# A change to a kernel

A Trainium2 kernel in Tile for eight cores. Each change is traced through the code before it is run; then its result is given, and at the end why.

## The inputs

From the reference program:

~~~python
kernel_name = 'mk_flamingo_gated_d1_seqx_r2_a09311'
~~~

The reference program's inputs, by name, type and shape, before any split over the cores:

~~~text
x: bfloat16 [2, 1024, 2048]
ctx_4096: bfloat16 [2, 2048, 2048]
g_xattn: bfloat16 [1]
g_ffn: bfloat16 [1]
L0_xattn_x1_scale: bfloat16 [1]
L0_xattn_x1_zp: bfloat16 [1]
L0_xattn_x2_scale: bfloat16 [1]
L0_xattn_x2_zp: bfloat16 [1]
L0_ffn_route_w: bfloat16 [8, 2048]
L0_ffn_A: bfloat16 [8, 16, 2048]
L0_ffn_Bw: bfloat16 [8, 2048, 16]
~~~

## The kernel

This version passes the check below.

~~~python
from concourse import bass, mybir
from concourse.libnrt import (
    PhysicalAddress,
    get_dma_mask_from_physical,
    logical_to_physical_core_id,
)
from concourse.masks import make_identity
BF = mybir.dt.bfloat16
F32 = mybir.dt.float32
U8 = mybir.dt.uint8
U32 = mybir.dt.uint32
ALU = mybir.AluOpType
ACTF = mybir.ActivationFunctionType
POOL = mybir.EngineType.Pool
SP = mybir.EngineType.SP
PE = mybir.EngineType.PE
ACT = mybir.EngineType.Activation
DVE = mybir.EngineType.DVE
D = 2048
KT = 16
MT = 4
DH = 1024
HX = 138
EPS = 1e-5
def input_shard_spec():
    return {
        "x": ("core_a", ("core_b", "hbm"), None),
        "ctx_4096": ("core_a", "core_b", "hbm"),
        "L0_ffn_A": (None, None, "hbm"),
        "L0_ffn_route_w": (None, "hbm"),
        "L0_ffn_Bw": (None, "hbm", None),
    }
def _phys(arm, rank):
    base = arm.logical - arm.logical % 8
    return logical_to_physical_core_id(base + rank, arm.node_id_4 & 1, trn_type="TRN2")
def _dst(arm, rank, ap, sem):
    pa = PhysicalAddress.from_phys(_phys(arm, rank))
    return bass.Dst(ap, rid=pa.rid, pnc=pa.pnc, write_sem=sem.sem)
def _mask(arm, rank):
    return get_dma_mask_from_physical(arm.pa.phys, _phys(arm, rank))
ORDER = """
xs:0,1 xs:0,0 scm xs:0,2 scv xs:0,3 cp1:0,A xc:0 cp2:0,A w_a xp1:0,0,V w_r w_ae:A cp1:1,V
w_re:V xp2:0,0,A xp1:0,1,V w_s cp2:1,V xp2:0,1,A xt:0,0 xp1:0,3,V xe:0,0,A xt:0,1 cp1:2,V
w_se p1:0,0 xe:0,1,A xp1:0,2,V cp1:3,A p1:0,1 ldx cp2:2,V xp2:0,2,V xp2:0,3,A p1:0,2 cp2:3,V
xt:0,2 cp1:4,A xt:0,3 cp1:5,V p1:0,3 xe:0,2,V xe:0,3,A cp2:4,V cp1:6,A cp1:7,V
XG:Q0,B0,B1,Q1,Q2,Q3 p1:1,0 p1:1,1 p1:1,2 p1:0,4 cp2:5,V cp2:7,A p1:1,3 xs:1,0 p1:1,4
cp2:6,A xs:1,3 p1:0,5 xs:1,1 p1:1,5 xs:1,2 p1:0,6 ld p1:0,7 xc:1 p1:1,6 p1:1,7 xp1:1,2,A
xp1:1,0,V p1:0,8 xp1:1,1,V p1:0,9 xp1:1,3,A xp2:1,2,V p1:0,10 xp2:1,1,V xp2:1,0,A xt:1,2
xp2:1,3,V xt:1,1 xe:1,2,V p1:0,11 rq:5,A xe:1,1,V xt:1,0 rq:4,V xt:1,3 gm xe:1,0,A p1:1,8
xe:1,3,V XT ga p1:1,9 p1:0,12 rq:6,V p1:1,10 rq:7,V p1:0,13 gv p1:0,14 p1:0,15 p1:1,11
px:0,0 p1:1,12 px:0,1 hi:0,0 p1:1,13 p1:1,14 hi:0,1 pl:0,0 p1:1,15 sq:0,0 pl:0,1 m2:3,2,0
pt:0,0 sq:0,1 px:1,0 pt:0,1 ev:0,0,A px:1,1 m2:2,0,0 m2:2,0,2 ev:0,1,V hi:1,0 ph:0,0 pk1:0
hi:1,1 ph:0,1 pl:1,0 sq:1,0 m2:2,1,0 pl:1,1 sq:1,1 pt:1,0 pk2:0 pt:1,1 ev:1,0,V m2:2,0,4
ev:1,1,A pk1:1 m2:2,0,6 ph:1,0 ph:1,1 m2:3,2,2 m2:2,0,8 pk2:1 XM:H0,H1 sws m2:2,0,10 ro:1
m2:2,0,12 m2:2,0,14 w_b px:2,0 wt:1 m2:3,2,4 w_be:A m2:3,2,6 m2:2,1,2 wc:1 ro:0 m2:2,1,4
hi:2,0 ff:1,0 ff:1,1 sq:2,0 m2:2,1,6 rs:1,1 m2:2,1,8 rs:1,0 m2:2,1,10 pl:2,0 m2:2,1,12
m2:2,1,14 wt:0 pt:2,0 px:2,1 m2:3,0,0 ev:2,0,A wc:0 ff:0,0 m2:3,0,2 rs:0,0 hi:2,1 m2:3,0,4
sq:2,1 m2:3,0,6 pl:2,1 m2:3,1,0 pk1:2 pt:2,1 m2:3,1,2 ev:2,1,V ph:2,0 m2:3,2,8 ff:0,1 ph:2,1
rs:0,1 m2:3,0,8 pk2:2 XM:O1,O0,H2 m2:3,0,10 m2:3,0,12 m2:3,0,14 m2:3,1,4 px:3,0 m2:3,1,6
m2:3,1,8 ro:2 hi:3,0 m2:3,1,10 m2:3,1,12 sq:3,0 m2:3,1,14 m2:3,2,10 m2:3,2,12 px:3,1
m2:3,2,14 wt:2 px:3,2 hi:3,1 pl:3,0 hi:3,2 wc:2 pl:3,1 pt:3,0 sq:3,1 pl:3,2 ff:2,0 sq:3,2
ev:3,0,V pt:3,1 ff:2,1 rs:2,0 ev:3,1,A pt:3,2 ph:3,0 rs:2,1 ev:3,2,A ph:3,1 pk1:3 ph:3,2
pk2:3 XM:O2,H3 ro:3 wt:3 wc:3 ff:3,0 ff:3,1 rs:3,0 rs:3,1 XO:3
"""
def _row0(rank, m):
    a, c, h = rank // 4, rank // 2 % 2, rank % 2
    return a * 1024 + c * 512 + (h * 256, (1 - h) * 256, 128, 384)[m]
def kernel(tc, ins, outs):
    nc = tc.nc
    x = ins["x"][:, :, :].flatten_outer_dims()
    ctx = ins["ctx_4096"][:, :, :].flatten_outer_dims()
    out = outs[0][:, :, :].flatten_outer_dims()
    with (
        tc.sbuf_pool(name="const", bufs=1) as cp,
        tc.sbuf_pool(name="big", bufs=1) as bp,
        tc.sbuf_pool(name="work", bufs=2) as wp,
        tc.psum_pool(name="pmm", bufs=5) as pmm,
        tc.psum_pool(name="ptp", bufs=2) as ptp,
        tc.psum_pool(name="phl", bufs=1) as phl,
    ):
        q2p = [bp.tile([128, 2, DH], BF, name=f"q2_{k}") for k in range(4)]
        cus = [bp.tile([128, 2, DH], U8, name=f"cus{k}") for k in range(2)]
        cur = bp.tile([128, 4, DH], U8, name="cur")
        q2 = [q2p[k // 2][:, k % 2, :] for k in range(8)]
        q2r = bp.tile([128, 8, DH], BF, name="q2r")
        obuf = bp.tile([128, MT, 7, DH], BF, name="obuf")
        rx = bp.tile([128, MT, HX], F32, name="rx")
        rsw = bp.tile([128, 136], F32, name="rsw")
        x_p = [bp.tile([128, D], BF, name=f"x_p{m}") for m in range(2)]
        x_sb = [bp.tile([128, D], BF, name="x_sb0"), x_p[1]]
        q1A = [bp.tile([128, KT, 128], BF, name=f"q1A{m}") for m in range(2)]
        q1R = bp.tile([128, 3, KT, 128], BF, name="q1R")
        xR = bp.tile([128, 3, DH], BF, name="xR")
        xA = bp.tile([128, DH], BF, name="xA")
        hx = [bp.tile([128, HX], F32, name=f"hx{m}") for m in range(MT)]
        res = [bp.tile([128, DH], BF, name=f"res{m}") for m in range(MT)]
        ctx2 = [wp.tile([128, 2, DH], BF, name=f"ctx{k}", tag="r4", bufs=4) for k in range(4)]
        ctx_sb = [ctx2[k // 2][:, k % 2, :] for k in range(8)]
        W = cp.tile([128, 8, 136], BF, name="W")
        BT = cp.tile([128, DH], BF, name="BT")
        a_sb = cp.tile([128, DH], BF, name="a_sb")
        rw_sb = cp.tile([8, DH], BF, name="rw_sb")
        b_sb = cp.tile([128, 8, 128], BF, name="b_sb")
        sc6 = cp.tile([1, 8], BF, name="sc6")
        def load_ctx(k):
            nc.sync.dma_start(out=ctx_sb[k], in_=ctx[k * 128 : (k + 1) * 128, :])
        nc.sync.dma_start(out=x_sb[0][:, 0:DH], in_=x[0:128, 0:DH])
        nc.scalar.dma_start(out=x_sb[0][:, DH:D], in_=x[0:128, DH:D])
        load_ctx(0)
        SCAL = (
            (2, "L0_xattn_x1_scale", nc.scalar),
            (3, "L0_xattn_x1_zp", nc.scalar),
            (0, "L0_xattn_x2_scale", nc.gpsimd),
            (1, "L0_xattn_x2_zp", nc.gpsimd),
            (4, "g_xattn", nc.gpsimd),
            (5, "g_ffn", nc.gpsimd),
        )
        for j, key, eng in SCAL:
            eng.dma_start(out=sc6[:, j : j + 1], in_=ins[key][:].unsqueeze(0))
        pid = nc.sync.partition_id()
        khalf = ((pid // 2) % 2) * DH
        def load_xp(m, dst):
            rows = slice(m * 128, (m + 1) * 128)
            nc.sync.dma_start(out=dst[:, 0:DH], in_=x[rows, bass.ds(khalf, DH)])
            nc.sync.dma_start(out=dst[:, DH:D], in_=x[rows, bass.ds(DH - khalf, DH)])
        load_xp(0, x_p[0])
        nc.sync.dma_start(
            out=a_sb[:], in_=ins["L0_ffn_A"][:, :, :].rearrange("e r d -> (e r) d")
        )
        nc.sync.dma_start(out=rw_sb[:], in_=ins["L0_ffn_route_w"][:, :])
        for k in range(1, 8):
            load_ctx(k)
        def ldx():
            nc.vector.memset(x_p[1][0:1, 0:2], 0.0)
            load_xp(1, x_p[1])
        def ld():
            nc.vector.memset(b_sb[0:1, 0, 0:2], 0.0)
            nc.sync.dma_start(out=xA[:], in_=x[0:128, bass.ds((pid % 2) * DH, DH)])
            nc.sync.dma_start(
                out=b_sb[:],
                in_=ins["L0_ffn_Bw"][:, :, :].rearrange("e (p t) r -> p e (t r)", p=128),
            )
        ones = cp.tile([128, 128], BF, name="ones")
        eps = cp.tile([128, 1], F32, name="eps")
        warm = cp.tile([128, 1], F32, name="warm")
        ident = cp.tile([128, 128], BF, name="ident")
        iota8 = cp.tile([128, 8], F32, name="iota8")
        sc = cp.tile([128, 8], F32, name="sc")
        s2, z2, s1, z1 = (sc[:, j : j + 1] for j in range(4))
        nz1 = cp.tile([128, 1], F32, name="nz1")
        nz2 = cp.tile([128, 1], F32, name="nz2")
        r2 = cp.tile([128, 1], F32, name="r2")
        s1q = cp.tile([128, 1], F32, name="s1q")
        s1e = cp.tile([128, 1], F32, name="s1e")
        g2 = cp.tile([128, 2], F32, name="g2")
        ccf = cp.tile([128, 1], F32, name="ccf")
        SW = cp.tile([128, 136], F32, name="SW")
        SWs = cp.tile([128, 136], F32, name="SWs")
        b2 = cp.tile([128, 8, 8, 16], BF, name="b2")
        make_identity(nc, ident[:])
        nc.gpsimd.iota(
            iota8[:], pattern=[[1, 8]], base=0, channel_multiplier=0,
            allow_small_or_imprecise_dtypes=True,
        )
        pend = {}
        def scm():
            pend["sc"] = phl.tile([128, 8], F32, name="hl")
            nc.tensor.matmul(
                pend["sc"][:, 0:4], lhsT=ones[0:1, :], rhs=sc6[:, 0:4], start=True, stop=True
            )
        def scv():
            nc.vector.tensor_copy(sc[:, 0:4], pend["sc"][:, 0:4])
            nc.vector.reciprocal(r2[:], s2)
            nc.vector.tensor_scalar(nz2[:], z2, -1.0, None, op0=ALU.mult)
            nc.vector.tensor_scalar(nz1[:], z1, -1.0, None, op0=ALU.mult)
            nc.vector.tensor_tensor(s1q[:], s1, s1, op=ALU.mult)
            nc.vector.tensor_scalar(s1e[:], s1q[:], EPS, None, op0=ALU.mult)
        def spin(n):
            wm = phl.tile([128, 128], F32, name="hl")
            for _ in range(n):
                nc.tensor.matmul(wm[:], lhsT=ones[:], rhs=ones[:], start=True, stop=True)
        def gm():
            pend["g"] = phl.tile([128, 8], F32, name="hl")
            nc.tensor.matmul(
                pend["g"][:, 0:2], lhsT=ones[0:1, :], rhs=sc6[:, 4:6], start=True, stop=True
            )
        def ga():
            nc.scalar.activation(g2[:], pend["g"][:, 0:2], ACTF.Tanh)
        def gv():
            nc.vector.scalar_tensor_tensor(
                ccf[:], g2[:, 0:1], s1, s2, op0=ALU.mult, op1=ALU.mult
            )
        cu = [None] * 8
        def cp1(k, eng):
            if k < 4:
                t = wp.tile([128, DH], U8, name="cu8", bufs=4)
                cu[k] = t[:]
            else:
                cu[k] = cus[k // 2 - 2][:, k % 2, :]
            if eng is nc.scalar:
                nc.scalar.activation(
                    cu[k], ctx_sb[k], ACTF.Identity, bias=z2, scale=r2[:]
                )
            else:
                eng.tensor_scalar(
                    cu[k], ctx_sb[k], r2[:], z2, op0=ALU.mult, op1=ALU.add
                )
        def sub(eng, dst, src, z, nz):
            if eng is nc.scalar:
                nc.scalar.activation(dst, src, ACTF.Identity, bias=nz, scale=1.0)
            else:
                eng.tensor_scalar(dst, src, z, None, op0=ALU.subtract)
        def evac(eng, dst, src):
            if eng is nc.scalar:
                nc.scalar.copy(dst, src)
            else:
                eng.tensor_copy(dst, src)
        def cp2(k, eng):
            sub(eng, q2[k], cu[k], z2, nz2[:])
        def rq(k, eng):
            sub(eng, q2r[:, k, :], cur[:, k - 4, :], z2, nz2[:])
        xst, xa, xb = [None] * 2, [None] * 2, [None] * 2
        xu, xq, xtp = [None] * 2, [None] * 2, [[None] * 4 for _ in range(2)]
        def xs(m, c):
            if xst[m] is None:
                xst[m] = wp.tile([128, 4, 6], F32, name="st")
                xu[m] = wp.tile([128, D], U8, name="xu", bufs=1)
                xq[m] = wp.tile([128, D], BF, name="xq", bufs=1)
            nc.vector.bn_stats(xst[m][:, c, :], x_sb[m][:, c * 512 : (c + 1) * 512])
        def xc(m):
            mv = wp.tile([128, 2], F32, name="mv")
            xa[m] = wp.tile([128, 1], F32, name="qa")
            xb[m] = wp.tile([128, 1], F32, name="qb")
            ng = wp.tile([128, 1], F32, name="ng")
            nc.vector.bn_aggr(mv[:], xst[m][:].rearrange("p c s -> p (c s)"))
            nc.scalar.activation(xa[m][:], mv[:, 1:2], ACTF.Sqrt, bias=s1e[:], scale=s1q[:])
            nc.vector.tensor_scalar(ng[:], mv[:, 0:1], -1.0, None, op0=ALU.mult)
            nc.vector.reciprocal(xa[m][:], xa[m][:])
            nc.vector.scalar_tensor_tensor(
                xb[m][:], ng[:], xa[m][:], z1, op0=ALU.mult, op1=ALU.add
            )
        def xp1(m, c, eng):
            sl = slice(c * 512, (c + 1) * 512)
            if eng is nc.scalar:
                nc.scalar.activation(
                    xu[m][:, sl], x_p[m][:, sl], ACTF.Identity, bias=xb[m][:], scale=xa[m][:]
                )
            else:
                eng.tensor_scalar(
                    xu[m][:, sl], x_p[m][:, sl], xa[m][:], xb[m][:], op0=ALU.mult, op1=ALU.add
                )
        def xp2(m, c, eng):
            sl = slice(c * 512, (c + 1) * 512)
            sub(eng, xq[m][:, sl], xu[m][:, sl], z1, nz1[:])
        def xt(m, c):
            xtp[m][c] = ptp.tile([128, 4, 128], BF, name="tp")
            for j in range(4):
                o = c * 512 + j * 128
                nc.tensor.transpose(xtp[m][c][:, j, :], xq[m][:, o : o + 128], ident[:])
        def xe(m, c, eng):
            dst = q1A[m][:, c * 4 : (c + 1) * 4, :]
            if eng is nc.scalar:
                nc.scalar.copy(dst, xtp[m][c][:])
            else:
                nc.vector.tensor_copy(dst, xtp[m][c][:])
        def w_a():
            pend["a"] = ptp.tile([128, 8, 128], BF, name="tp")
            for j in range(8):
                nc.tensor.transpose(
                    pend["a"][:, j, :], a_sb[:, j * 128 : (j + 1) * 128], ident[:]
                )
        def w_ae(eng):
            evac(eng, W[:, :, 0:128], pend["a"][:])
        def w_r():
            pend["r"] = ptp.tile([128, 8, 8], BF, name="tp")
            for kt in range(8):
                nc.tensor.transpose(
                    pend["r"][:, kt, :], rw_sb[:, kt * 128 : (kt + 1) * 128], ident[0:8, 0:8]
                )
        def w_re(eng):
            evac(eng, W[:, :, 128:136], pend["r"][:])
        def w_b():
            pend["b"] = ptp.tile([128, 8, 128], BF, name="tp")
            for j in range(8):
                nc.tensor.transpose(
                    pend["b"][:, j, :], b2[:, j, :, :].rearrange("p e r -> p (e r)"), ident[:]
                )
        def w_be(eng):
            dst = BT[:].rearrange("e (p t) -> e t p", t=8)
            if eng is nc.scalar:
                nc.scalar.copy(dst, pend["b"][:])
            else:
                nc.vector.tensor_copy(dst, pend["b"][:])
        def w_s():
            pend["s"] = phl.tile([128, 136], F32, name="hl")
            for kt in range(8):
                nc.tensor.matmul(
                    pend["s"][:], lhsT=ones[:], rhs=W[:, kt, :], start=(kt == 0), stop=(kt == 7)
                )
        def w_se():
            nc.scalar.copy(SW[:], pend["s"][:])
        def q1(m, k):
            return q1A[0][:, k, :] if m == 0 else q1R[:, m - 1, k, :]
        CH = [[(0, 512), (512, 512)]] * 3 + [[(0, 512), (512, 384), (896, 128)]]
        acc_ps = {}
        def mm(m, n, k):
            o, w = CH[m][n]
            if k == 0:
                acc_ps[m, n] = pmm.tile([128, 512], F32, name="mm")
            rhs = q2[k][:, o : o + w] if k < 8 else q2r[:, k - 8, o : o + w]
            nc.tensor.matmul(
                acc_ps[m, n][:, 0:w], lhsT=q1(m, k), rhs=rhs,
                start=(k == 0), stop=(k == KT - 1),
            )
        def p1(m, k):
            for n in range(2):
                mm(m, n, k)
        def m2(m, n, k):
            mm(m, n, k)
            mm(m, n, k + 1)
        x2 = [None] * MT
        acc = [wp.tile([128, 2, 4], F32, name="acc", bufs=4) for _ in range(MT)]
        hi_t, lo_t, tp_t, xT_t, fp_t = {}, {}, {}, {}, {}
        hlp = [None] * MT
        whT = [None] * MT
        def px(m, n):
            o, w = CH[m][n]
            if x2[m] is None:
                x2[m] = wp.tile([128, DH], F32, name=f"x2_{m}", tag="r4", bufs=4)
            xin = xR[:, m - 1, o : o + w] if m else xA[:, o : o + w]
            nc.vector.scalar_tensor_tensor(
                x2[m][:, o : o + w], acc_ps[m, n][:, 0:w], ccf[:], xin,
                op0=ALU.mult, op1=ALU.add,
            )
        def hi(m, n):
            o, w = CH[m][n]
            hi_t[m, n] = wp.tile([128, 512], BF, name="hi", bufs=3)
            nc.scalar.activation(
                hi_t[m, n][:, 0:w], x2[m][:, o : o + w], ACTF.Copy,
                accum_out=acc[m][:, 0, n : n + 1],
            )
        def sq(m, n):
            o, w = CH[m][n]
            junk = wp.tile([128, 512], BF, name="junk")
            nc.scalar.activation(
                junk[:, 0:w], x2[m][:, o : o + w], ACTF.Square,
                bias=x2[m][:, 0:1], scale=-1.0, accum_out=acc[m][:, 1, n : n + 1],
            )
        def pl(m, n):
            o, w = CH[m][n]
            lo_t[m, n] = wp.tile([128, 512], BF, name="lo", bufs=3)
            nc.vector.tensor_tensor(
                lo_t[m, n][:, 0:w], x2[m][:, o : o + w], hi_t[m, n][:, 0:w], op=ALU.subtract
            )
        def pt(m, n):
            nb = CH[m][n][1] // 128
            tp_t[m, n] = ptp.tile([128, 2, nb, 128], BF, name="tp")
            for h, src in ((0, hi_t[m, n]), (1, lo_t[m, n])):
                for j in range(nb):
                    nc.tensor.transpose(
                        tp_t[m, n][:, h, j, :], src[:, j * 128 : (j + 1) * 128], ident[:]
                    )
        def ev(m, n, eng):
            nb = CH[m][n][1] // 128
            xT_t[m, n] = wp.tile([128, 2, 4, 128], BF, name="x2T", bufs=3)
            evac(eng, xT_t[m, n][:, :, 0:nb, :], tp_t[m, n][:])
        def ph(m, n):
            o, w = CH[m][n]
            nb = w // 128
            if n == 0:
                hlp[m] = phl.tile([128, 136], F32, name="hl")
            for h, w0 in ((0, 0), (1, 128)):
                for j in range(nb):
                    nc.tensor.matmul(
                        hlp[m][:, w0:136], lhsT=xT_t[m, n][:, h, j, :],
                        rhs=W[:, o // 128 + j, w0:136],
                        start=(n == 0 and h == 0 and j == 0),
                        stop=(n == len(CH[m]) - 1 and h == 1 and j == nb - 1),
                    )
        rvo = [wp.tile([128, 1], F32, name="rvo", bufs=4) for _ in range(MT)]
        def pk1(m):
            t2 = wp.tile([128, 2], F32, name="t2")
            d = wp.tile([128, 1], F32, name="d")
            nc.vector.tensor_reduce(
                t2[:], acc[m][:, :, 0 : len(CH[m])], axis=mybir.AxisListType.X, op=ALU.add
            )
            nc.vector.tensor_scalar(hx[m][:, 136:138], t2[:], 1.0 / DH, None, op0=ALU.mult)
            nc.vector.tensor_tensor(
                d[:], hx[m][:, 136:137], x2[m][:, 0:1], op=ALU.subtract
            )
            nc.vector.scalar_tensor_tensor(
                hx[m][:, 137:138], d[:], d[:], hx[m][:, 137:138],
                op0=ALU.mult, op1=ALU.subtract,
            )
            nc.vector.tensor_scalar(
                rvo[m][:], hx[m][:, 137:138], -0.5, EPS, op0=ALU.mult, op1=ALU.add
            )
        def pk2(m):
            nc.vector.tensor_copy(hx[m][:, 0:136], hlp[m][:])
        def sws():
            nc.vector.tensor_tensor(SWs[:], SW[:], rsw[:], op=ALU.add)
        wh_t = [None] * MT
        def ro(m):
            V = nc.vector
            def col(name, w=1, dt=F32):
                return wp.tile([128, w], dt, name=name)
            nm, dd, rv, coef, idf = col("nm"), col("dd"), col("rv"), col("coef"), col("idf")
            mx, w8 = col("mx", 8), col("w8", 8)
            idx = col("idx", 8, U32)
            sh, hc = col("sh", 136), col("hc", 136)
            own, oth = hx[m], rx[:, m, :]
            V.tensor_scalar(
                nm[:], oth[:, 136:137], own[:, 136:137], -0.5, op0=ALU.add, op1=ALU.mult
            )
            V.tensor_tensor(sh[:], own[:, 0:136], oth[:, 0:136], op=ALU.add)
            V.tensor_tensor(dd[:], own[:, 136:137], nm[:], op=ALU.add)
            V.scalar_tensor_tensor(
                rv[:], oth[:, 137:138], -0.5, rvo[m][:], op0=ALU.mult, op1=ALU.add
            )
            V.scalar_tensor_tensor(
                hc[:], SWs[:], nm[:], sh[:], op0=ALU.mult, op1=ALU.add
            )
            V.scalar_tensor_tensor(
                rv[:], dd[:], dd[:], rv[:], op0=ALU.mult, op1=ALU.add
            )
            V.max(mx[:], hc[:, 128:136])
            V.reciprocal(rv[:], rv[:])
            V.max_index(idx[:], mx[:], hc[:, 128:136])
            V.scalar_tensor_tensor(
                coef[:], mx[:, 0:1], rv[:], g2[:, 1:2], op0=ALU.mult, op1=ALU.mult
            )
            V.tensor_copy(idf[:], idx[:, 0:1])
            V.tensor_scalar(
                w8[:], iota8[:], idf[:], coef[:], op0=ALU.is_equal, op1=ALU.mult
            )
            wh_t[m] = wp.tile([128, 128], BF, name="wh")
            V.tensor_tensor(
                wh_t[m][:].rearrange("p (e r) -> p e r", e=8),
                hc[:, 0:128].rearrange("p (e r) -> p e r", e=8),
                w8[:].unsqueeze(2).broadcast_to([128, 8, 16]),
                op=ALU.mult,
            )
        def wt(m):
            tp_t[m, "w"] = ptp.tile([128, 128], BF, name="tp")
            nc.tensor.transpose(tp_t[m, "w"][:], wh_t[m][:], ident[:])
        def wc(m):
            whT[m] = wp.tile([128, 128], BF, name="whT")
            nc.vector.tensor_copy(whT[m][:], tp_t[m, "w"][:])
        def ff(m, n):
            fp_t[m, n] = pmm.tile([128, 512], F32, name="mm")
            nc.tensor.matmul(
                fp_t[m, n][:], lhsT=whT[m][:], rhs=BT[:, n * 512 : (n + 1) * 512],
                start=True, stop=True,
            )
        def rs(m, n):
            sl = slice(n * 512, (n + 1) * 512)
            nc.vector.tensor_tensor(res[m][:, sl], x2[m][:, sl], fp_t[m, n][:], op=ALU.add)
        NS = 39
        with tc.collective(
            replica_groups=[list(range(8))],
            shared_outs=[q2r[:, 0:4, :], cur[:], q1R[:], xR[:], rx[:], rsw[:], obuf[:]],
            sems=NS,
        ) as cc:
            SQ, SB, SX, SW_SEM, ST, SH, SO, S1 = 0, 4, 6, 7, 8, 10, 14, 18
            def send(arm, dsts, src):
                mask = 0xFFFF
                for rank, _, _ in dsts:
                    mask &= _mask(arm, rank)
                cc.remote_dma_fused(
                    [
                        bass.RemoteDMATransfer(
                            dma_engine_mask=mask,
                            srcs=[bass.Src(src)],
                            dsts=[_dst(arm, rank, ap, cc.sems[sem]) for rank, ap, sem in dsts],
                            alu_op=bass.HOSTGEN_ALU_COPY,
                        )
                    ]
                )
            def send_q2(arm, rank, k):
                if k < 2:
                    sl = slice(2 * k, 2 * k + 2)
                    send(arm, [(rank ^ 2, q2r[:, sl, :], SQ + k)], q2p[k][:])
                else:
                    sl = slice(2 * k - 4, 2 * k - 2)
                    send(arm, [(rank ^ 2, cur[:, sl, :], SQ + k)], cus[k - 2][:])
            def send_b(arm, rank, g):
                sl = slice(g * 8, (g + 1) * 8)
                send(arm, [(rank ^ 1, q1R[:, 0, sl, :], SB + g)], q1A[0][:, sl, :])
            def send_x(arm, rank):
                o = (1 - rank % 2) * DH
                send(arm, [(rank ^ 1, xR[:, 0, :], SX)], x_sb[0][:, o : o + DH])
            def send_t(arm, rank):
                h = rank % 2
                send(
                    arm,
                    [(r, q1R[:, 1 + h, :, :], ST + h) for r in (rank, rank ^ 1)],
                    q1A[1][:],
                )
                for r in (rank, rank ^ 1):
                    o = ((r % 2) ^ (rank // 2 % 2)) * DH
                    send(arm, [(r, xR[:, 1 + h, :], ST + h)], x_sb[1][:, o : o + DH])
            def send_hl(arm, rank, m):
                p = rank ^ 1
                md = (1, 0, 2, 3)[m]
                if m == 0:
                    send(arm, [(p, rsw[:], SW_SEM)], SW[:])
                send(arm, [(p, rx[:, md, :], SH + md)], hx[m][:])
            def recv_hl(m):
                cc.wait_inc(cc.sems[SH + m], 16, acquire=[rx[:, m, :]])
            def npop(arm, ranks):
                return sum(
                    bin(get_dma_mask_from_physical(_phys(arm, r), arm.pa.phys)).count("1")
                    for r in ranks
                )
            def store(rank, m, lo_, hi_):
                r0 = _row0(rank, m)
                c0 = (rank % 2) * DH
                src = obuf[:, m, rank - 1, lo_:hi_] if rank else res[m][:, lo_:hi_]
                nc.sync.dma_start(out=out[r0 : r0 + 128, c0 + lo_ : c0 + hi_], in_=src)
            def send_out(arm, rank, m):
                if rank:
                    sem = S1 + 7 * m + rank - 1
                    send(arm, [(0, obuf[:, m, rank - 1, :], sem)], res[m][:])
                    return
                store(0, m, 0, DH)
                for r in (2, 1, 4, 5, 6, 3, 7):
                    sem = cc.sems[S1 + 7 * m + r - 1]
                    cc.wait_inc(sem, npop(arm, [r]), acquire=[obuf[:, m, r - 1, :]])
                    store(r, m, 0, DH)
            def send_last(arm, rank):
                m = 3
                if rank:
                    for n in range(2):
                        sl = slice(n * 512, (n + 1) * 512)
                        sem = SO + n * 2 + rank // 4
                        send(arm, [(0, obuf[:, m, rank - 1, sl], sem)], res[m][:, sl])
                    return
                for n in range(2):
                    store(0, m, n * 512, n * 512 + 512)
                for n, die in ((0, 0), (1, 0), (0, 1), (1, 1)):
                    ranks = range(1, 4) if die == 0 else range(4, 8)
                    sl = slice(n * 512, (n + 1) * 512)
                    cc.wait_inc(
                        cc.sems[SO + n * 2 + die],
                        npop(arm, ranks),
                        acquire=[obuf[:, m, r - 1, sl] for r in ranks],
                    )
                    for r in ranks:
                        store(r, m, n * 512, n * 512 + 512)
            def XG(*items):
                for arm in tc.SwitchCoreId([POOL], n=256):
                    for it in items:
                        (send_b if it[0] == "B" else send_q2)(arm, arm.logical % 8, int(it[1:]))
                    send_x(arm, arm.logical % 8)
                for g in range(2):
                    sl = slice(g * 8, (g + 1) * 8)
                    cc.wait_inc(cc.sems[SB + g], 16, acquire=[q1R[:, 0, sl, :]])
                cc.wait_inc(cc.sems[SX], 16, acquire=[xR[:, 0, :]])
                for k in range(4):
                    got = q2r[:, 2 * k : 2 * k + 2, :] if k < 2 else cur[:, 2 * k - 4 : 2 * k - 2, :]
                    cc.wait_inc(cc.sems[SQ + k], 16, acquire=[got])
            def XT():
                for arm in tc.SwitchCoreId([POOL], n=256):
                    send_t(arm, arm.logical % 8)
                for h in range(2):
                    cc.wait_inc(
                        cc.sems[ST + h], 32, acquire=[q1R[:, 1 + h, :, :], xR[:, 1 + h, :]]
                    )
            def XM(*items):
                engs = [POOL, SP] if any(i[0] == "O" for i in items) else [POOL]
                for arm in tc.SwitchCoreId(engs, n=256):
                    rank = arm.logical % 8
                    for it in items:
                        m = int(it[1:])
                        if it[0] == "H":
                            send_hl(arm, rank, m)
                        else:
                            send_out(arm, rank, m)
                for it in items:
                    m = int(it[1:])
                    if it[0] == "H":
                        if m == 0:
                            cc.wait_inc(cc.sems[SW_SEM], 16, acquire=[rsw[:]])
                        recv_hl((1, 0, 2, 3)[m])
            def XO(m):
                for arm in tc.SwitchCoreId([POOL, SP], n=256):
                    send_last(arm, arm.logical % 8)
            steps = {
                f.__name__: f
                for f in (
                    scm, scv, gm, ga, gv, cp2, xs, xc, xp2, xt, w_a, w_ae, w_r, w_re, w_b,
                    w_s, w_se, p1, m2, px, hi, sq, pl, pt, ev, ph, pk1, pk2, sws, ro, wt,
                    wc, ff, rs, ldx, ld, rq, XG, XT, XM, XO, cp1, xp1, xe, w_be,
                )
            }
            with tc.manual_schedule(engines={PE, ACT, DVE, POOL}):
                nc.vector.memset(ones[:], 1.0)
                nc.vector.memset(eps[:], EPS)
                nc.scalar.activation(warm[:], eps[:], ACTF.Sqrt)
                for token in ORDER.split():
                    name, _, args = token.partition(":")
                    args = [
                        {"A": nc.scalar, "V": nc.vector}.get(a) or (int(a) if a.isdigit() else a)
                        for a in args.split(",")
                        if a
                    ]
                    steps[name](*args)
                    if name == "scv":
                        spin(30)
                    if token == "XT":
                        nc.gpsimd.tensor_copy(
                            b2[:].rearrange("p t e r -> p e t r"),
                            b_sb[:].rearrange("p e (t r) -> p e t r", r=16),
                        )
                    if token == "pk2:3":
                        spin(44)
~~~

## The check

Each version is built for the chip and then run in the instruction-level simulator with its race detector on. The run must end, and the outputs must be finite and agree with the reference within bounds. A version can fail by a data race, a semaphore race, a deadlock, NaN or inf, wrong values, a read of memory that it has not written, or a refusal by the build. The simulator fills memory that was never written with NaN and refuses most reads of bytes that still belong to an earlier tile. Tile gives a tile its slot at its first write; tiles of one tag take their slots in the order in which the code first writes them, while other ready work may be reordered; a deadlock over slots is found when the kernel is built.

## Change 1, to the kernel above

~~~diff
--- before.py
+++ after.py
@@ -605,8 +605,10 @@
                         if a
                     ]
                     steps[name](*args)
+                    if name == "w_s":
+                        spin(4)
                     if name == "scv":
-                        spin(30)
+                        spin(16)
                     if token == "XT":
                         nc.gpsimd.tensor_copy(
                             b2[:].rearrange("p t e r -> p e t r"),
~~~

### Trace

1. Hunk, first part: after the token `w_s`, `spin(4)` now runs. It makes one `phl.tile([128, 128], F32, name="hl")` and issues four matmuls of `ones` by `ones` into it. Hunk, second part: after `scv`, `spin(30)` becomes `spin(16)`: same tile, 14 fewer matmuls. The tag touched is `hl` in pool `phl`, with `bufs=1`, one PSUM bank. No semaphore of `NS = 39` is touched and no SBUF tile is added.

2. Operands of the added matmuls. `ones` is [128, 128] bf16, written by `nc.vector.memset(ones[:], 1.0)` before the ORDER loop, so its bytes exist. The output takes 128 fp32 columns, 512 bytes of a 2 KiB bank. Each matmul has `start=True, stop=True`, so nothing accumulates. These operands are legal.

3. PSUM space: `pmm` 5 banks, `ptp` 2, `phl` 1, total 8 of 8. The new tile shares the tag `hl`, so no bank is added; it must use the one existing slot.

4. Does the shorter spin after `scv` alter any dependency? `hl` is first `pend["sc"]`, written by `scm` and read by `nc.vector.tensor_copy(sc[:, 0:4], pend["sc"][:, 0:4])` in `scv`. That reader precedes the spin in code. `wm` is never read, so its last accessors are its own PE matmuls: 16 rather than 30. The count feeds nothing and only time changes.

5. Who holds `hl` at the new spin? Order of first writes so far: `pend["sc"]`, `wm` (16 matmuls), `pend["s"]`. `w_s` writes `pend["s"]` with eight matmuls, kt 0 to 7. Its reader is `nc.scalar.copy(SW[:], pend["s"][:])` in `w_se`. A tile's release depends on all its accessors, so the slot is free only after `w_se`.

6. Where does `w_se` stand? ORDER reads `w_s cp2:1,V xp2:0,1,A xt:0,0 xp1:0,3,V xe:0,0,A xt:0,1 cp1:2,V w_se`. The new spin comes directly after `w_s`, so its first matmul must wait for an ACT instruction eight tokens later. That alone is only a late start, provided ACT can reach `w_se` without PE.

7. Can ACT reach it? The loop runs under `tc.manual_schedule(engines={PE, ACT, DVE, POOL})`; its body is not printed, but its name and the hand-made ORDER list mean that these engines keep the written order. ACT between the two points: `xp2:0,1,A`, then `xe:0,0,A`, then `w_se`. `xe:0,0` is `nc.scalar.copy(dst, xtp[m][c][:])`, which reads `xtp[0][0]`.

8. Who writes `xtp[0][0]`? `xt:0,0`, four PE transposes. PE in written order: the eight `w_s` matmuls, four spin matmuls, `xt:0,0`, `xt:0,1`. The chain is: spin waits for `w_se` (slot); `w_se` stands behind `xe:0,0` on ACT; `xe:0,0` waits for `xt:0,0` (data); `xt:0,0` stands behind the spin on PE. That closes into a cycle. As `tc.manual_schedule` keeps the written order on PE and ACT (step 7), neither engine can step past its head.

9. Could a second slot or an early release break the cycle? `tc.psum_pool(name="phl", bufs=1)` gives one slot, and `pend["s"]` has its only reader still ahead. All eight banks are taken by the pools anyway.

10. Do other `hl` users show the same overlap? `gm` is read by `ga` before `ph:0,0`; `ph:0,1` is followed by `pk2:0` before `ph:1,0`; `spin(44)` follows `pk2:3`, the reader of `hlp[3]`. In each of these the reader precedes the next first write, so the new site is the only one that inverts it.

11. Weighing: the second part of the hunk is harmless. The first asks for the sole `hl` slot while its holder's reader sits behind PE work queued after the spin. This holds at any timing, and a slot cycle is found while the kernel is built, ahead of any data fault. The forecast is a deadlock over the `hl` slot.

Verdict before the run: it deadlocks (chance of passing: 3 in 100).

### Result

The version deadlocked.

~~~text
concourse.bass_interp.DeadlockException: Deadlock detected!
Tile hl_286 (needed by I-287, InstMatmult from kernel.py::181) is waiting for a slot of tag 'hl' (without tag= or offset=, a tile's tag is its name) of pool 'phl' (bufs=1); all of that tag's slots are held by hl_277.
If the tiles on a line above must be live at the same time, raise bufs= for their tag or give some of them another tag.
Core 0, ins I-288, InstMatmult from kernel.py::181 deadlocked waiting for instruction I-287, InstMatmult from kernel.py::181 to start in instruction I-288
Core 0, ins I-289, InstMatmult from kernel.py::181 deadlocked waiting for instruction I-288, InstMatmult from kernel.py::181 to start in instruction I-289
Core 0, ins I-294, InstMatmult from kernel.py::259 deadlocked waiting for instruction I-290, InstMatmult from kernel.py::181 to start in instruction I-294
Core 0, ins I-295, InstMatmult from kernel.py::259 deadlocked waiting for instruction I-294, InstMatmult from kernel.py::259 to start in instruction I-295
Core 0, ins I-296, InstMatmult from kernel.py::259 deadlocked waiting for instruction I-294, InstMatmult from kernel.py::259 to start in instruction I-296
Core 0, ins I-297, InstMatmult from kernel.py::259 deadlocked waiting for instruction I-294, InstMatmult from kernels/tile_own_6
~~~

## Trying a fix

Steps 5 to 8 found this fault. `hl_286` is the tile of `spin(4)`, first written by I-287; its holder `hl_277` is `pend["s"]`. I-294, behind I-290, is likely the first transpose of `xt:0,0`. The spin must follow `w_se`, the holder's reader.

~~~diff
--- before.py
+++ after.py
@@ -606,5 +606,5 @@
                     ]
                     steps[name](*args)
-                    if name == "w_s":
+                    if name == "w_se":
                         spin(4)
                     if name == "scv":
~~~

At `w_se` the reader of `pend["s"]` is already queued, and ACT needs only `xt:0,0` from PE before it, which now precedes the spin. `xt:0,1` precedes it too. The count of four and the 16 after `scv` stay, and no bank or semaphore is added. The next `hl` tile, in `gm`, waits only for spin matmuls ahead of it on PE. A second hidden fault seems unlikely. Chance of passing: 96 in 100.

The patched version passed the check.

The run confirms that the build completes and the check passes once `spin(4)` follows `w_se`; not run on a chip. The patch cures the fault and keeps both counts. It gives up the place directly after `w_s`, and `p1:0,0` now queues behind a wait for the ACT copy. "ACT needs only `xt:0,0` from PE before it" is too narrow: `w_se` also needs `w_s`, `w_ae:A` needs `w_a`, and the ACT work that reads `sc` needs `scm` through `scv`. All of these also precede the spin.

## Why change 1 failed

The deciding rule comes from the code and the message: `phl` has `bufs=1`, so a tile named `hl` gets the slot only after every accessor of its holder is done. A reader of the holder must therefore not depend on work queued behind the new first write. Before the change, the next `hl` request after `w_s` was `gm`, well past `w_se`, and that distance protected these lines.

On a chip. The build stops while the instructions are being ordered, so no program exists and nothing reaches a chip.

The trace in hindsight. The forecast was right, and steps 6 to 8 decided it.

Step 7 rested on the unprinted body of `tc.manual_schedule`, and said so; the deadlock supports its reading. The passing run of the patched version supports it too, since that version moves only the spin, from before `xt:0,0` to after `w_se`, and leaves the counts of 4 and 16 as they were. This fits step 4, by which the shorter spin after `scv` changes no dependency. Step 10's claim that the other `hl` sites have their readers first fits the patched version, which keeps `spin(44)` and the `gm` and `ph` sites.

To carry over. When filler matmuls that allocate a tile are added to a manually ordered kernel, find every access of the holder whose slot the tile must take, and check that none of them, and nothing queued before them on their engines, depends, directly or through other engines, on the new first write or on work queued behind it.
